# A change to a kernel

A Trainium2 kernel in raw Bass. Each change is traced through the code before it is run; then its result is given, and at the end why.

## The inputs

The reference program's inputs, by name, type and shape:

~~~text
x: float32 [128, 128, 128]
adj: float32 [128, 128, 128]
L0_gnn_W_q: float32 [128, 128]
L0_gnn_W_k: float32 [128, 128]
L0_gnn_W_v: float32 [128, 128]
L0_gnn_W_e: float32 [8, 1]
L0_gnn_W_o: float32 [128, 128]
L1_gnn_w_se: float32 [3, 128]
L1_gnn_b_se: float32 [3]
L1_gnn_conv1_w: float32 [128, 128, 1]
L1_gnn_bn1_g: float32 [128]
L1_gnn_bn1_b: float32 [128]
L1_gnn_bn1_m: float32 [128]
L1_gnn_bn1_v: float32 [128]
L1_gnn_conv2_w: float32 [128, 128, 17]
L1_gnn_bn2_g: float32 [128]
L1_gnn_bn2_b: float32 [128]
L1_gnn_bn2_m: float32 [128]
L1_gnn_bn2_v: float32 [128]
L1_gnn_w_msg: float32 [128, 128]
L1_gnn_b_msg: float32 [128]
L1_gnn_w_ih: float32 [384, 256]
L1_gnn_b_ih: float32 [384]
L1_gnn_w_hh: float32 [384, 128]
L1_gnn_b_hh: float32 [384]
L2_gnn_W_w: float32 [128, 128]
L2_gnn_W_b: float32 [128]
L2_gnn_a_w: float32 [256]
L2_gnn_a_b: float32 [1]
L3_gnn_W: float32 [128, 128]
L3_gnn_a: float32 [4, 64]
~~~

## The kernel

This version passes the check below. Parts that the changes do not touch are left out, as marked.

~~~python
from contextlib import ExitStack
import concourse.bass as bass
from concourse import mybir
F32 = mybir.dt.float32
BF16 = mybir.dt.bfloat16
ALU = mybir.AluOpType
ACT = mybir.ActivationFunctionType
AX = mybir.AxisListType.X
N = 128
GB = 4
W = GB * N
GROUPS = N // GB
H0, D0 = 8, 16
H3, D3 = 4, 32
TAPS, PAD = 17, 8
Q = N // 4
QP = Q + PAD // 2
EPS = 1e-5
NEG0 = -1.0e30
NEG3 = -9.0e15
SLOPE = 0.2
NS = 3
KS = 3 * NS
HC = N + 2
GC = N + H3
DMA = 16
(C_G1, C_B1, C_M1, C_V1, C_G2, C_B2, C_M2, C_V2, C_BIR, C_BIZ, C_BIN, C_BHR, C_BHZ, C_BHN, C_A1, C_A2,
 C_WB) = range(17)
NCOL = 17
R_WE, R_BM, R_WB, R_AB = 0, H0, H0 + N, H0 + 2 * N
NROW = H0 + 2 * N + 1
WQ, WK, WV, WO, W1, WM, WL2, WL2N, WL3, WL3T, WHH = (N * i for i in range(11))
WIC, WIN, WC2 = N * 13, N * 16, N * 19
NMAT = N * (19 + TAPS)
def build(nc, x_n, x_t, adj_n, adj_t, mats, wse, cols, rows, bse, att3, out):
    with ExitStack() as ctx:
        def sb(name, shape, dt=F32):
            return ctx.enter_context(nc.sbuf_tensor(name, shape, dt))
        def ps(name, shape, dt=F32):
            return ctx.enter_context(nc.psum_tensor(name, shape, dt))
        def sem(name):
            return ctx.enter_context(nc.semaphore(name))
        wm = sb("wm", [128, NMAT])
# ... lines 44 to 63 left out
        l3w = sb("l3w", [128, GC])
# ... lines 65 to 70 left out
        xt = [sb(f"xt{p}", [128, W]) for p in range(2)]
# ... lines 72 to 127 left out
        x3 = [sb(f"x3{p}", [128, W]) for p in range(2)]
        x3T = sb("x3T", [128, W])
        h3 = sb("h3", [128, GB, GC])
        z3 = sb("z3", [128, 2, W])
        l3 = sb("l3", [128, 2, W])
        nm3 = sb("nm3", [128, 2, GB])
        e3 = sb("e3", [128, 2, W])
        sum3 = sb("sum3", [128, 2, GB])
        rec3 = sb("rec3", [128, 2, GB])
        p3 = sb("p3", [128, 2, W])
        pT3 = sb("pT3", [128, 2, W])
        o3T = sb("o3T", [128, W])
# ... lines 140 to 145 left out
        S = [ps("S0", [128, W]), ps("S1", [128, W])]
        T = ps("T", [128, W])
        O = ps("O", [128, W])
        M = ps("M", [128, 2, W])
        L = ps("L", [128, 2, W])
# ... lines 151 to 169 left out
        def g(t, b):
            return t[:, b * N:(b + 1) * N]
        def per(t):
            return t.rearrange("p (b n) -> p b n", b=GB)
        def phases(t):
            return t.rearrange("p (b c r) -> p c b r", b=GB, c=4)
        def wide(s):
            return s.unsqueeze(2).broadcast_to([128, GB, N])
        def wait(eng, s, value):
            if isinstance(value, int) and value <= 0:
                return
            eng.wait_ge(s, value)
        def phases_of(t):
            return [not isinstance(t, int) or 0 <= t - d < GROUPS for d in (0, 1, 2, 3, 4, -1)]
        def steps(eng, step):
            for t in range(6):
                step(t // 2, t % 2, phases_of(t))
            with eng.Fori(3, GROUPS // 2 - 1) as k:
                step(k, 0, [True] * 6)
                step(k, 1, [True] * 6)
            for t in range(GROUPS - 2, GROUPS + 4):
                step(t // 2, t % 2, phases_of(t))
        block = ctx.enter_context(nc.Block())
        @block.sync
        def _(sp):
            def load(t, p):
                for dst, src in ((xt, x_t), (an, adj_n), (xn, x_n)):
                    sp.dma_start(dst[p][:, :], src[:, bass.ds(t * W, W)]).then_inc(loaded[p], DMA)
            def load_t(t, p):
                sp.dma_start(at[p][:, :], adj_t[:, bass.ds(t * W, W)]).then_inc(loaded_t[p], DMA)
            def load_t_next(t, p):
                sp.wait_ge(q["num_ps"], t - 1)
                load_t(t, p)
            def load_next(t, p):
                sp.wait_ge(q["v_ps"], t + 1)
                sp.wait_ge(q["res0_done"], t + 1)
                sp.wait_ge(q["mask3_ready"], t + 1)
                load(t + 2, p)
            def store(t, p):
                sp.wait_ge(ln_out[3], t + 1)
                sp.dma_start(out[:, bass.ds(t * W, W)], xo[p][:, :]).then_inc(stored[p], DMA)
            sp.dma_start(wm[:, 0:WIC], mats[:, 0:WIC]).then_inc(q["wload"], DMA)
            load(0, 0)
            sp.dma_start(col[:, :], cols).then_inc(q["wcol"], DMA)
# ... lines 214 to 217 left out
            for h in range(H3):
                for j in range(2):
                    sp.dma_start(att[h * D3:(h + 1) * D3, j * H3 + h:j * H3 + h + 1],
                                 att3[h, j * D3:(j + 1) * D3].rearrange("(d o) -> d o", o=1))\
                        .then_inc(q["wcol"], DMA)
            sp.dma_start(wm[:, WIC:NMAT], mats[:, WIC:NMAT]).then_inc(q["wload"], DMA)
            load(1, 1)
            load_t(0, 0)
# ... lines 226 to 240 left out
            for t in range(GROUPS - 3, GROUPS):
                store(t, t % 2)
            sp.wait_ge(stored[0], DMA * GROUPS // 2)
            sp.wait_ge(stored[1], DMA * GROUPS // 2)
        @block.gpsimd
        def _(pool):
# ... lines 247 to 277 left out
            def rsqrt(i, u):
                pool.wait_ge(ln_aggr[i], u + 1)
                pool.tensor_tensor(veps[i][:, :], meanv[i][:, :, 1], eps4[:, :], ALU.add)\
                    .then_inc(ln_veps[i], 1)
                pool.wait_ge(ln_veps[i], u + 1)
                pool.tensor_tensor(rstd[i][:, :], veps[i][:, :], neghalf[:, :], ALU.pow)\
                    .then_inc(ln_rstd[i], 1)
            def k_heads(s):
                wait(pool, q["qk_ps"], 8 * s)
                pool.wait_ge(q["kT_ready"], s + 1)
                pool.tensor_tensor(kh[:, 0, :], kT[:, :], headm[:, 0:1].broadcast_to([128, W]), ALU.mult)\
                    .then_inc(q["kh_ready"], 1)
            def k_heads_rest(s, heads):
                for h in heads:
                    pool.tensor_scalar(kh[:, h, :], kT[:, :], headm[:, h:h + 1], 1.0, ALU.mult, ALU.mult)\
                        .then_inc(q["kh_ready"], 1)
            def step(k, p, phases_now):
                l0, l1, l2, l3, l3e, ahead = phases_now
                t = 2 * k + p
                m, u = t - 1, t - 2
                if l3e:
                    rsqrt(3, t - 4)
                if l1:
                    pool.wait_ge(q["hp_ready"], m + 1)
                    wait(pool, q["c2_ps"], m)
                    e, o = xs[:, 6:8], xs[:, 4:6]
                    tt = pool.tensor_tensor
                    tt(xs[:, 0:2].rearrange("p y b i -> p (y b i)"), e.rearrange("p y b i -> p (y b i)"),
                       o.rearrange("p y b i -> p (y b i)"), ALU.subtract)
                    tt(xs[:, 2], e[:, 1], o[:, 0], ALU.subtract)
                    tt(xs[:, 3, :, 0:QP - 1], e[:, 0, :, 1:QP], o[:, 1, :, 0:QP - 1], ALU.subtract)\
                        .then_inc(q["x1_ready"], 1)
                    pool.wait_ge(q["x1_ready"], m + 1)
                    x2l = xs[:, 0:6].rearrange("p (k y) b i -> p k y b i", y=2)
                    tt(xd[:, :, :, :], x2l[:, :, 0], x2l[:, :, 1], ALU.subtract)
                    tt(xf[:, :, :, 0:QP - 1], x2l[:, :, 0, :, 1:QP], x2l[:, :, 1, :, 0:QP - 1], ALU.subtract)\
                        .then_inc(q["x2_ready"], 1)
                if l2:
                    rsqrt(2, u)
                if l1:
                    pool.wait_ge(loaded_t[1 - p], (k + p) * DMA)
                    pool.wait_ge(q["em_ready"], m + 1)
                    wait(pool, q["nmp_ps"], m)
                    pool.tensor_tensor(aT[:, :], em[:, :], at[1 - p][:, :], ALU.mult).then_inc(q["aT_done"], 1)
                if l1:
                    pool.wait_ge(q["n_ready"], m + 1)
                    wait(pool, q["y_done"], m)
                    pool.tensor_tensor(dx[:, :], x1T[:, :], nT[:, :], ALU.subtract)
                    pool.tensor_tensor(nx[:, :], x1T[:, :], nT[:, :], ALU.add).then_inc(q["dx_done"], 1)
                if l0:
                    rsqrt(0, t)
                if ahead:
                    k_heads(t + 1)
                    k_heads_rest(t + 1, range(1, 4))
                if l1:
                    rsqrt(1, m)
                if ahead:
                    k_heads_rest(t + 1, range(4, H0))
            k_heads(0)
            k_heads_rest(0, range(1, H0))
            steps(pool, step)
        @block.tensor
        def _(pe):
            mm = nc.tensor.matmul
            pe.wait_ge(q["ones_set"], 1)
            pe.wait_ge(q["wcol"], 12 * DMA)
            pe.wait_ge(q["wload"], 2 * DMA)
            mm(M[:, 0, 0:NROW - 1], ones[0:1, :], row[:, 0:NROW - 1], start=True, stop=True)\
                .then_inc(q["rows_ps"], 1)
            mm(M[0:1, 1, 0:2], col[:, C_WB:C_WB + 1], col[:, C_A1:C_A2 + 1], start=True, stop=True)\
                .then_inc(q["brow_ps"], 1)
            mm(L[:, 0, 0:2], wm[:, WL2N:WL2N + N], col[:, C_A1:C_A2 + 1], start=True, stop=True)
            mm(S[0][:, 0:2 * H3], wm[:, WL3T:WL3T + N], att[:, :], start=True, stop=True).then_inc(q["wa_ps"], 1)
            pe.wait_ge(q["brow_set"], 1)
            mm(S[1][:, 0:2], ones[0:1, :], brow[:, :], start=True, stop=True).then_inc(q["bl2_ps"], 1)
            pe.wait_ge(q["prep"], 1)
            def transpose4(dst, src):
                for b in range(GB):
                    last = nc.tensor.transpose(g(dst, b), g(src, b), ident[:, :])
                return last
            def project(s, p, k):
                pe.wait_ge(loaded[p], (k + 1) * 3 * DMA)
                wait(pe, q["sc_ready"], 8 * s)
                wait(pe, q["pT3_ready"], H3 * (s - 3))
                mm(S[0][:, :], wm[:, WQ:WQ + N], xt[p][:, :], start=True, stop=True).then_inc(q["q_ps"], 1)
                mm(S[1][:, :], wm[:, WK:WK + N], xt[p][:, :], start=True, stop=True).then_inc(q["k_ps"], 1)
            def project_v(s, p):
                wait(pe, q["res0_done"], s)
                for b in range(GB):
                    last = mm(g(T, b), g(xt[p], b), wm[:, WV:WV + N], start=True, stop=True)
                last.then_inc(q["v_ps"], 1)
            def scores(s, h):
                if h == 0:
                    pe.wait_ge(q["mask0_ready"], s + 1)
                    pe.wait_ge(q["qT_ready"], s + 1)
                pe.wait_ge(q["kh_ready"], 8 * s + h + 1)
                wait(pe, q["sc_ready"], 8 * s + h - 1)
                mm(S[h % 2][:, :], identb[:, :], mask0[:, :], start=True, stop=False, skip_group_check=True)
                for b in range(GB):
                    last = mm(g(S[h % 2], b), g(qT, b), g(kh[:, h, :], b), start=False, stop=True,
                              skip_group_check=True)
                last.then_inc(q["qk_ps"], 1)
            def probs_T(s, h):
                pe.wait_ge(q["p_ready"], 8 * s + h + 1)
                wait(pe, q["pT_ready"], 8 * s + h)
                if h == 0:
                    pe.wait_ge(q["v_ready"], s + 1)
                transpose4(T, p0[:, h % 2, :]).then_inc(q["tr_ps"], 1)
            def values(s, h):
                pe.wait_ge(q["pT_ready"], 8 * s + h + 1)
                if h == 0:
                    wait(pe, q["oT_ready"], s)
                r = slice(32 * (h // 2), 32 * (h // 2) + 32)
                for b in range(GB):
                    c = (b * H0 + h) * 32
                    last = mm(O[r, b * N:(b + 1) * N], vpad[:, c:c + 32], g(pT0[:, h % 2, :], b),
                              start=(h % 2 == 0 and b == 0), stop=(h % 2 == 1), skip_group_check=True)
                last.then_inc(q["pv_ps"], 1)
            def project_out(s):
                pe.wait_ge(q["oT_ready"], s + 1)
                for b in range(GB):
                    last = mm(g(T, b), g(oT, b), wm[:, WO:WO + N], start=True, stop=True)
                last.then_inc(q["wo_ps"], 1)
            def tap(t):
                return wm[:, WC2 + t * N:WC2 + (t + 1) * N]
            def products(slot, src, weights, start=False):
                for c, w in enumerate(weights):
                    last = mm(phases(M[:, 1, :])[:, slot], w,
                              src[:, :, c:c + Q], start=(start and c == 0), stop=True, skip_group_check=True)
                return last
            def conv(m, i):
# ... lines 409 to 427 left out
            def gate(bank, j, parts, done, first=True):
                for n, (w, src) in enumerate(parts):
                    last = mm(M[:, bank, :], wm[:, w + j * N:w + (j + 1) * N], src[:, :],
                              start=(first and n == 0), stop=(done is not None and n == len(parts) - 1))
                if done is not None:
                    last.then_inc(q[done], 1)
            def layer1(m, i):
                if i == 0:
                    pe.wait_ge(ln_out[0], m + 1)
                    wait(pe, q["g2_done"], m)
                    transpose4(M[:, 0, :], x1).then_inc(q["x1t_ps"], 1)
                if i == 1:
                    pe.wait_ge(q["x1T_ready"], m + 1)
                    wait(pe, ln_out[1], m)
                    mm(M[:, 1, :], wm[:, W1:W1 + N], x1T[:, :], start=True, stop=True).then_inc(q["c1_ps"], 1)
                    mm(M[0:KS, 0, :], wse_s[:, :], x1T[:, :], start=True, stop=True).then_inc(q["d_ps"], 1)
                if i == 2:
                    pe.wait_ge(q["dd_ready"], m + 1)
                    for b in range(GB):
                        last = mm(g(M[:, 0, :], b), g(x1T, b), wm[:, WM:WM + N], start=True, stop=True)
                    last.then_inc(q["msg_ps"], 1)
                if i == 3:
                    pe.wait_ge(q["lr_done"], m + 1)
                    pe.wait_ge(q["m1_done"], m + 1)
                    for b in range(GB):
                        last = mm(g(M[:, 0, :], b), g(ll, b), g(lr, b), start=True, stop=True)
                    last.then_inc(q["arg_ps"], 1)
                conv(m, i)
                if i == 6:
                    pe.wait_ge(q["aT_done"], m + 1)
                    pe.wait_ge(q["msg_ready"], m + 1)
                    for b in range(GB):
                        last = mm(g(M[:, 0, :], b), g(msg, b), g(aT, b), start=True, stop=True)
                    last.then_inc(q["nmp_ps"], 1)
                if i == 7:
                    pe.wait_ge(q["nmT_ready"], m + 1)
                    gate(0, 0, [(WHH, x1T), (WIN, nmT)], None)
                if i == 8:
                    pe.wait_ge(q["xc_ready"], m + 1)
                    gate(0, 0, [(WIC, xcT)], "r_ps", first=False)
                    gate(1, 1, [(WHH, x1T), (WIN, nmT), (WIC, xcT)], "z_ps")
                if i == 9:
                    pe.wait_ge(q["tr_ready"], m + 1)
                    gate(0, 2, [(WHH, x1T)], "ghn_ps")
                    pe.wait_ge(q["tz_ready"], m + 1)
                    gate(1, 2, [(WIC, xcT), (WIN, nmT)], "gin_ps")
                if i == 12:
                    pe.wait_ge(q["y_done"], m + 1)
                    transpose4(M[:, 1, :], yT).then_inc(q["yt_ps"], 1)
            def layer2(u, i, p):
                if i == 0:
                    pe.wait_ge(ln_out[1], u + 1)
                    wait(pe, q["r3_done"], u - 1)
                    transpose4(L[:, 0, :], x2).then_inc(q["x2t_ps"], 1)
                if i == 1:
                    pe.wait_ge(q["x2T_ready"], u + 1)
                    for b in range(GB):
                        c = (b % 2) * HC
                        last = mm(L[:, b // 2, c:c + HC], g(x2T, b), l2w[:, :], start=True, stop=True)
                    last.then_inc(q["h2_ps"], 1)
                if i == 3:
                    pe.wait_ge(q["hg_done"], u + 1)
                    for b in range(GB):
                        c = (b % 2) * HC
                        last = mm(L[:, b // 2, c:c + HC], g(at[p], b), hg[:, b, :], start=True, stop=True)
                    last.then_inc(q["num_ps"], 1)
            def layer3(t, u, i, p, l0, l2):
                if i == 4:
                    pe.wait_ge(ln_out[2], u + 1)
                    if l2:
                        pe.wait_ge(q["r2_done"], u + 2)
                    else:
                        pe.wait_ge(q["r3_done"], u)
                    transpose4(L[:, 0, :], x3[p]).then_inc(q["x3t_ps"], 1)
                if i == 5:
                    pe.wait_ge(q["x3T_ready"], u + 1)
                    for b in range(GB):
                        c = (b % 2) * GC
                        last = mm(L[:, b // 2, c:c + GC], g(x3T, b), l3w[:, :], start=True, stop=True)
                    last.then_inc(q["h3_ps"], 1)
                if 6 <= i < 6 + H3:
                    h = i - 6
                    if h == 0:
                        pe.wait_ge(q["h3_ready"], u + 1)
                        pe.wait_ge(q["mask3_kept"], u + 1)
                    else:
                        pe.wait_ge(q["z3_ready"], H3 * u + h)
                    mm(L[:, 0, :], wa2b[:, h, :], x3T[:, :], start=True, stop=False)
                    mm(L[:, 0, :], identb[:, :], mask3_late[:, :], start=False, stop=True)\
                        .then_inc(q["e3_ps"], 1)
                if 8 <= i < 8 + H3:
                    h = i - 8
                    pe.wait_ge(q["p3_ready"], H3 * u + h + 1)
                    if l0 and h == 0:
                        pe.wait_ge(q["sc_ready"], H0 * t + H0)
                    if h >= 2:
                        pe.wait_ge(q["pT3_ready"], H3 * u + h - 1)
                    transpose4(S[h % 2], p3[:, h % 2, :]).then_inc(q["tr3_ps"], 1)
                if 9 <= i < 9 + H3:
                    h = i - 9
                    pe.wait_ge(q["pT3_ready"], H3 * u + h + 1)
                    for b in range(GB):
                        last = mm(L[32 * h:32 * h + 32, 1, b * N:(b + 1) * N], h3[:, b, h * D3:(h + 1) * D3],
                                  g(pT3[:, h % 2, :], b), start=(b == 0), stop=True, skip_group_check=True)
                    last.then_inc(q["pv3_ps"], 1)
            def layer3_out(u):
                pe.wait_ge(q["o3T_ready"], u + 1)
                pe.wait_ge(q["z3_ready"], H3 * u + H3)
                transpose4(L[:, 0, :], o3T).then_inc(q["o3n_ps"], 1)
            def step(k, p, phases_now):
                l0, l1, l2, l3, l3e, ahead = phases_now
                t = 2 * k + p
                for i in range(SLOTS):
                    if l0:
                        if 0 <= i < H0:
                            scores(t, i)
                        if 0 <= i - 2 < H0:
                            probs_T(t, i - 2)
                    if l1:
                        layer1(t - 1, i)
                    if l0:
                        if 0 <= i - 3 < H0:
                            values(t, i - 3)
                        if i == H0 + 3:
                            project_out(t)
                    if l2:
                        layer2(t - 2, i, p)
                    if l3:
                        layer3(t, t - 3, i, 1 - p, l0, l2)
                        if i == SLOTS - 1:
                            layer3_out(t - 3)
                    if ahead:
                        if i == SLOTS - 2:
                            project(t + 1, 1 - p, k + p)
                        if i == SLOTS - 1:
                            project_v(t + 1, 1 - p)
            project(0, 0, 0)
            project_v(0, 0)
            steps(pe, step)
        @block.scalar
        def _(act):
            fn = nc.scalar.activation
            def project(s):
                act.wait_ge(q["q_ps"], s + 1)
                wait(act, q["qk_ps"], 8 * s)
                fn(qT[:, :], S[0][:, :], ACT.Copy, scale=float(D0) ** -0.5).then_inc(q["qT_ready"], 1)
                act.wait_ge(q["k_ps"], s + 1)
                wait(act, q["kh_ready"], 8 * s)
                fn(kT[:, :], S[1][:, :], ACT.Copy).then_inc(q["kT_ready"], 1)
            def project_v(s):
                act.wait_ge(q["v_ps"], s + 1)
                wait(act, q["pv_ps"], 8 * s)
                src = T[:, :].rearrange("p (m e d) -> p m e d", e=2, d=D0)
                dst = vpad[:, :].rearrange("p (m e f d) -> p m e f d", e=2, f=2, d=D0)
                fn(dst[:, :, 0, 0, :], src[:, :, 0, :], ACT.Copy)
                fn(dst[:, :, 1, 1, :], src[:, :, 1, :], ACT.Copy).then_inc(q["v_ready"], 1)
            def exps(s, h):
                act.wait_ge(q["nm_ready"], 8 * s + h + 1)
                wait(act, q["p_ready"], 8 * s + h - 1)
                for b in range(GB):
                    last = fn(g(e0[:, h % 2, :], b), g(sc0[:, h % 2, :], b), ACT.Exp, bias=nm0[:, h % 2, b:b + 1],
                              accum_out=sum0[:, h % 2, b:b + 1])
                last.then_inc(q["exp_done"], 1)
            def probs_T(s, h):
                act.wait_ge(q["tr_ps"], 8 * s + h + 1)
                wait(act, q["pv_ps"], 8 * s + h - 1)
                fn(pT0[:, h % 2, :], T[:, :], ACT.Copy).then_inc(q["pT_ready"], 1)
            def layer1(m, i):
                if i == 0:
                    act.wait_ge(q["x1t_ps"], m + 1)
                    wait(act, q["y_done"], m)
                    fn(x1T[:, :], M[:, 0, :], ACT.Copy).then_inc(q["x1T_ready"], 1)
                if i == 1:
                    act.wait_ge(q["c1_ps"], m + 1)
                    wait(act, q["c2_ps"], m)
                    fn(xs[:, 4:8, :, PAD // 4:PAD // 4 + Q],
                       phases(M[:, 1, :]), ACT.Relu, bias=bnb[:, 0:1], scale=bns[:, 0:1])\
                        .then_inc(q["hp_ready"], 1)
                    act.wait_ge(q["d_ps"], m + 1)
                    wait(act, q["lr_done"], m)
                    fn(dd[:, :], M[0:KS, 0, :], ACT.Identity, bias=bse_s[:, :]).then_inc(q["dd_ready"], 1)
                if i == 2:
                    act.wait_ge(q["dd_ready"], m + 1)
                    fn(sql[:, :], dd[:, :], ACT.Square, scale=sel[:, 2:3], bias=sel[:, 1:2])
                    fn(sqr[:, :], dd[:, :], ACT.Square, scale=sel[:, 1:2], bias=sel[:, 2:3])\
                        .then_inc(q["sq_ready"], 1)
                    act.wait_ge(q["m1_done"], m + 1)
                    wait(act, q["nmp_ps"], m)
                    fn(msg[:, :], m1[:, :], ACT.Relu).then_inc(q["msg_ready"], 1)
                if i == 3:
                    act.wait_ge(q["arg_ps"], m + 1)
                    wait(act, q["aT_done"], m)
                    fn(em[:, :], M[:, 0, :], ACT.Exp).then_inc(q["em_ready"], 1)
                if i == 6:
                    act.wait_ge(q["nmp_ps"], m + 1)
                    wait(act, q["gin_ps"], m)
                    fn(nmT[:, :], M[:, 0, :], ACT.Copy).then_inc(q["nmT_ready"], 1)
                if i == 7:
                    act.wait_ge(q["u_done"], m + 1)
                    fn(xcT[:, :], u1[:, :], ACT.Relu, bias=bnb[:, 1:2]).then_inc(q["xc_ready"], 1)
                if i == 8:
                    act.wait_ge(q["r_ps"], m + 1)
                    wait(act, q["rr_done"], m)
                    fn(tr[:, :], M[:, 0, :], ACT.Tanh, bias=gb[:, 0:1], scale=0.5).then_inc(q["tr_ready"], 1)
                    act.wait_ge(q["z_ps"], m + 1)
                    wait(act, q["zd_done"], m)
                    fn(tz[:, :], M[:, 1, :], ACT.Tanh, bias=gb[:, 1:2], scale=0.5).then_inc(q["tz_ready"], 1)
                if i == 10:
                    act.wait_ge(q["g2_done"], m + 1)
                    wait(act, q["dx_done"], m)
                    fn(nT[:, :], g2[:, :], ACT.Tanh, bias=col[:, C_BIN:C_BIN + 1]).then_inc(q["n_ready"], 1)
            def layer2(u, i):
                if i == 0:
                    act.wait_ge(q["x2t_ps"], u + 1)
                    wait(act, q["h2_ps"], u)
                    fn(x2T[:, :], L[:, 0, :], ACT.Copy).then_inc(q["x2T_ready"], 1)
                if i == 1:
                    act.wait_ge(q["hb_done"], u + 1)
                    wait(act, q["wr_done"], u)
                    fn(eg[:, :, :], h2[:, :, N:HC], ACT.Exp).then_inc(q["eg_ready"], 1)
            def layer3(u, i):
                if i == 4:
                    act.wait_ge(q["x3t_ps"], u + 1)
                    wait(act, q["e3_ps"], H3 * u)
                    fn(x3T[:, :], L[:, 0, :], ACT.Copy).then_inc(q["x3T_ready"], 1)
                if i == 5:
                    act.wait_ge(q["h3_ps"], u + 1)
                    wait(act, q["pv3_ps"], H3 * u)
                    fn(h3[:, :, :].rearrange("p (a b) c -> p a (b c)", a=2), L[:, 0:2, 0:2 * GC], ACT.Copy)\
                        .then_inc(q["h3_ready"], 1)
                if 8 <= i < 8 + H3:
                    h = i - 8
                    act.wait_ge(q["tr3_ps"], H3 * u + h + 1)
                    wait(act, q["pv3_ps"], H3 * u + h - 1)
                    fn(pT3[:, h % 2, :], S[h % 2][:, :], ACT.Copy).then_inc(q["pT3_ready"], 1)
                if 6 <= i < 6 + H3:
                    h = i - 6
                    if h == 0:
                        act.wait_ge(q["h3_ready"], u + 1)
                    act.wait_ge(q["e3_ps"], H3 * u + h + 1)
                    wait(act, q["l3_done"], H3 * u + h - 1)
                    for b in range(GB):
                        last = fn(g(z3[:, h % 2, :], b), g(L[:, 0, :], b), ACT.Identity,
                                  bias=h3[:, b, N + h:N + h + 1])
                    last.then_inc(q["z3_ready"], 1)
                if 7 <= i < 7 + H3:
                    h = i - 7
                    act.wait_ge(q["nm3_ready"], H3 * u + h + 1)
                    wait(act, q["p3_ready"], H3 * u + h - 1)
                    for b in range(GB):
                        last = fn(g(e3[:, h % 2, :], b), g(l3[:, h % 2, :], b), ACT.Exp,
                                  bias=nm3[:, h % 2, b:b + 1], accum_out=sum3[:, h % 2, b:b + 1])
                    last.then_inc(q["exp3_done"], 1)
            act.wait_ge(q["prep"], 1)
            def step(k, p, phases_now):
                l0, l1, l2, l3, l3e, ahead = phases_now
                t = 2 * k + p
                for i in range(SLOTS):
                    if l0:
                        if 0 <= i - 1 < H0:
                            exps(t, i - 1)
                        if 0 <= i - 2 < H0:
                            probs_T(t, i - 2)
                        if i == H0 + 3:
                            act.wait_ge(q["pv_ps"], 8 * t + 8)
                            wait(act, q["wo_ps"], t)
                            fn(oT[:, :], O[:, :], ACT.Copy).then_inc(q["oT_ready"], 1)
                    if l1:
                        layer1(t - 1, i)
                    if l2:
                        layer2(t - 2, i)
                    if l3:
                        layer3(t - 3, i)
                        if i == SLOTS - 2:
                            act.wait_ge(q["pv3_ps"], H3 * (t - 3) + H3)
                            wait(act, q["o3n_ps"], t - 3)
                            fn(o3T[:, :], L[:, 1, :], ACT.Copy).then_inc(q["o3T_ready"], 1)
                    if ahead:
                        if i == SLOTS - 2:
                            project(t + 1)
                        if i == SLOTS - 1:
                            project_v(t + 1)
            project(0)
# ... lines 711 to 713 left out
        def _(dve):
# ... lines 715 to 754 left out
            def layer_norm(i, u, src):
                for b in range(GB):
                    last = v.bn_stats(stats[i][:, b, :], g(src, b))
                last.then_inc(ln_stats[i], 1)
                dve.wait_ge(q["prep"], 1)
                dve.wait_ge(ln_stats[i], u + 1)
                for b in range(GB):
                    last = v.bn_aggr(meanv[i][:, b, :], stats[i][:, b, :])
                last.then_inc(ln_aggr[i], 1)
            def layer_norm_end(i, u, src, dst):
                dve.wait_ge(ln_rstd[i], u + 1)
                dve.wait_ge(ln_aggr[i], u + 1)
                for b in range(GB):
                    last = v.tensor_scalar(g(dst, b), g(src, b), meanv[i][:, b, 0:1], rstd[i][:, b:b + 1],
                                           ALU.subtract, ALU.mult)
                last.then_inc(ln_out[i], 1)
            def masks(s, p, k):
                dve.wait_ge(loaded[p], (k + 1) * 3 * DMA)
                wait(dve, q["qk_ps"], 8 * s)
                v.tensor_scalar(mask0[:, :], an[p][:, :], 0.0, NEG0, ALU.is_equal, ALU.mult)\
                    .then_inc(q["mask0_ready"], 1)
            def masks3(s, p):
                wait(dve, q["mask3_kept"], s - 1)
                v.tensor_scalar(mask3[p][:, :], an[p][:, :], 0.0, NEG3, ALU.is_le, ALU.mult)\
                    .then_inc(q["mask3_ready"], 1)
            def keep_mask3(u, p):
                dve.wait_ge(q["mask3_ready"], u + 1)
                wait(dve, q["e3_ps"], H3 * u)
                v.tensor_copy(mask3_late[:, :], mask3[p][:, :]).then_inc(q["mask3_kept"], 1)
            def scores(s, h, p):
                dve.wait_ge(q["qk_ps"], 8 * s + h + 1)
                wait(dve, q["exp_done"], 8 * s + h - 1)
                v.scalar_tensor_tensor(out=sc0[:, h % 2, :], in0=an[p][:, :], scalar=we[:, h:h + 1],
                                       in1=S[h % 2][:, :], op0=ALU.mult, op1=ALU.add).then_inc(q["sc_ready"], 1)
                dve.wait_ge(q["sc_ready"], 8 * s + h + 1)
                v.tensor_reduce(nm0[:, h % 2, :], per(sc0[:, h % 2, :]), AX, ALU.max, negate=True)\
                    .then_inc(q["nm_ready"], 1)
            def norm(s, h):
                dve.wait_ge(q["exp_done"], 8 * s + h + 1)
                v.reciprocal(rec0[:, h % 2, :], sum0[:, h % 2, :]).then_inc(q["rec_done"], 1)
                dve.wait_ge(q["rec_done"], 8 * s + h + 1)
                wait(dve, q["tr_ps"], 8 * s + h - 1)
                v.tensor_tensor(per(p0[:, h % 2, :]), per(e0[:, h % 2, :]), wide(rec0[:, h % 2, :]), ALU.mult)\
                    .then_inc(q["p_ready"], 1)
            def front_end(s, p):
                dve.wait_ge(q["wo_ps"], s + 1)
                wait(dve, ln_out[0], s)
                v.tensor_tensor(r0[:, :], T[:, :], xn[p][:, :], ALU.add).then_inc(q["res0_done"], 1)
                dve.wait_ge(q["res0_done"], s + 1)
                layer_norm(0, s, r0)
            def layer1(m, i):
# ... lines 806 to 862 left out
                    layer_norm(1, m, M[:, 1, :])
                if i == 13:
                    wait(dve, q["x2t_ps"], m)
                    wait(dve, q["r2_done"], m)
                    layer_norm_end(1, m, M[:, 1, :], x2)
            def layer2(u, i, p):
                if i == 1:
                    dve.wait_ge(q["h2_ps"], u + 1)
                    wait(dve, q["hg_done"], u)
                    for a in range(2):
                        last = v.tensor_tensor(h2[:, 2 * a:2 * a + 2, :],
                                               L[:, a, 0:2 * HC].rearrange("p (b c) -> p b c", c=HC),
                                               bl2.unsqueeze(1).broadcast_to([128, 2, HC]), ALU.add)
                    last.then_inc(q["hb_done"], 1)
                if i == 2:
                    dve.wait_ge(q["hb_done"], u + 1)
                    dve.wait_ge(q["eg_ready"], u + 1)
                    wait(dve, q["num_ps"], u)
                    v.tensor_tensor(hg[:, :, 0:N], h2[:, :, 0:N], wide(eg[:, :, 1]), ALU.mult)
                    v.tensor_copy(hg[:, :, N:HC], eg[:, :, 1:2].broadcast_to([128, GB, 2])).then_inc(q["hg_done"], 1)
                if i == 3:
                    num = L[:, 0:2, 0:2 * HC].rearrange("p a (b c) -> p a b c", c=HC)
                    dve.wait_ge(q["num_ps"], u + 1)
                    v.tensor_tensor(dn[:, :].rearrange("p (a b) -> p a b", a=2), num[:, :, :, N],
                                    eg[:, :, 0].rearrange("p (a b) -> p a b", a=2), ALU.mult)\
                        .then_inc(q["dn_done"], 1)
                    dve.wait_ge(q["dn_done"], u + 1)
                    v.reciprocal(rdn[:, :], dn[:, :]).then_inc(q["rdn_done"], 1)
                    dve.wait_ge(q["rdn_done"], u + 1)
                    v.tensor_tensor(wr[:, :], rdn[:, :], eg[:, :, 0], ALU.mult).then_inc(q["wr_done"], 1)
                    dve.wait_ge(q["wr_done"], u + 1)
                    dve.wait_ge(ln_out[1], u + 1)
                    wait(dve, ln_out[2], u)
                    for b in range(GB):
                        last = v.scalar_tensor_tensor(out=g(r2, b), in0=num[:, b // 2, b % 2, 0:N],
                                                      scalar=wr[:, b:b + 1], in1=g(x2, b),
                                                      op0=ALU.mult, op1=ALU.add)
                    last.then_inc(q["r2_done"], 1)
                    dve.wait_ge(q["r2_done"], u + 1)
                    layer_norm(2, u, r2)
                if i == 4:
                    wait(dve, q["x3t_ps"], u - 1)
                    wait(dve, q["r3_done"], u - 1)
                    layer_norm_end(2, u, r2, x3[p])
            def layer3(u, i):
                if 7 <= i < 7 + H3:
                    h = i - 7
                    dve.wait_ge(q["exp3_done"], H3 * u + h + 1)
                    v.reciprocal(rec3[:, h % 2, :], sum3[:, h % 2, :]).then_inc(q["rec3_done"], 1)
                    dve.wait_ge(q["rec3_done"], H3 * u + h + 1)
                    wait(dve, q["tr3_ps"], H3 * u + h - 1)
                    v.tensor_tensor(per(p3[:, h % 2, :]), per(e3[:, h % 2, :]), wide(rec3[:, h % 2, :]),
                                    ALU.mult).then_inc(q["p3_ready"], 1)
                if 6 <= i < 6 + H3:
                    h = i - 6
                    dve.wait_ge(q["z3_ready"], H3 * u + h + 1)
                    wait(dve, q["exp3_done"], H3 * u + h - 1)
                    v.scalar_tensor_tensor(out=l3[:, h % 2, :], in0=z3[:, h % 2, :], scalar=SLOPE,
                                           in1=z3[:, h % 2, :], op0=ALU.mult, op1=ALU.max)\
                        .then_inc(q["l3_done"], 1)
                    dve.wait_ge(q["l3_done"], H3 * u + h + 1)
                    v.tensor_reduce(nm3[:, h % 2, :], per(l3[:, h % 2, :]), AX, ALU.max, negate=True)\
                        .then_inc(q["nm3_ready"], 1)
            def layer3_end(u, p, k):
                dve.wait_ge(q["o3n_ps"], u + 1)
                dve.wait_ge(ln_out[2], u + 1)
                wait(dve, ln_out[3], u)
                v.tensor_tensor(r3[:, :], L[:, 0, :], x3[p][:, :], ALU.add).then_inc(q["r3_done"], 1)
                dve.wait_ge(q["r3_done"], u + 1)
                layer_norm(3, u, r3)
            def step(k, p, phases_now):
                l0, l1, l2, l3, l3e, ahead = phases_now
                t = 2 * k + p
                for i in range(SLOTS):
                    if l0:
                        if 0 <= i < H0:
                            scores(t, i, p)
                        if 0 <= i - 1 < H0:
                            norm(t, i - 1)
                    if l3e:
                        if i == 0:
                            layer3_end(t - 4, p, k)
                        if i == 1:
                            wait(dve, stored[p], (k - 2) * DMA)
                            layer_norm_end(3, t - 4, r3, xo[p])
                    if l1:
                        layer1(t - 1, i)
                    if l2:
                        layer2(t - 2, i, p)
                    if l3:
                        layer3(t - 3, i)
                    if ahead and i == H0 + 2:
                        masks(t + 1, 1 - p, k + p)
                    if l0:
                        if i == H0 + 3:
                            front_end(t, p)
                        if i == H0 + 4:
                            wait(dve, q["x1t_ps"], t)
                            layer_norm_end(0, t, r0, x1)
                            masks3(t, p)
                    if l2 and i == H0 + 3:
                        keep_mask3(t - 2, p)
            masks(0, 0, 0)
            steps(dve, step)
SLOTS = 14
def kernel(**inputs):
# ... lines 969 to 998 left out
    args = [nc.dram_tensor(f"in_{n}", a.shape, F32, kind="ExternalInput").ap() for n, a in arrays.items()]
    out = nc.dram_tensor("out_x", (N, N * N), F32, kind="ExternalOutput").ap()
# ... lines 1001 to 1004 left out
~~~

## The check

Each version is built for the chip and then run in the instruction-level simulator with its race detector on. The run must end, and the outputs must be finite and agree with the reference within bounds. A version can fail by a data race, a semaphore race, a deadlock, NaN or inf, wrong values, a read of memory that it has not written, or a refusal by the build. The simulator fills memory that was never written with NaN and refuses most reads of bytes that still belong to an earlier tile. The race detector takes semaphore waits and drains, with what follows from them, as order. Queue order serves between TensorE's matmuls and transposes, except in the row-tile case below; on another engine it does not order a compute instruction's write after an earlier compute instruction's read, whatever the distance. It also counts as data races, when nothing orders them, two engines on one PSUM bank and 32-partition quadrant, reads included; two matmuls from different row tiles of one tiling mode into one bank and quadrant; and two Pool instructions in which different Q7 cores both read or both write the same 16 partitions, the cores being counted from each operand's start partition. A wait on an engine's compute instruction covers its earlier compute instructions. Most reads of SBUF or PSUM bytes last written under another tensor's name are refused, padding included.

## Change 1, to the kernel above

~~~diff
--- before.py
+++ after.py
@@ -328,11 +328,11 @@
                     rsqrt(0, t)
                 if ahead:
                     k_heads(t + 1)
-                    k_heads_rest(t + 1, range(1, 4))
+                    k_heads_rest(t + 1, range(1, 2))
                 if l1:
                     rsqrt(1, m)
                 if ahead:
-                    k_heads_rest(t + 1, range(4, H0))
+                    k_heads_rest(t + 1, range(2, H0))
             k_heads(0)
             k_heads_rest(0, range(1, H0))
             steps(pool, step)
@@ -358,8 +358,9 @@
             def project(s, p, k):
                 pe.wait_ge(loaded[p], (k + 1) * 3 * DMA)
                 wait(pe, q["sc_ready"], 8 * s)
+                wait(pe, q["pT3_ready"], H3 * (s - 3) - 1)
+                mm(S[0][:, :], wm[:, WQ:WQ + N], xt[p][:, :], start=True, stop=True).then_inc(q["q_ps"], 1)
                 wait(pe, q["pT3_ready"], H3 * (s - 3))
-                mm(S[0][:, :], wm[:, WQ:WQ + N], xt[p][:, :], start=True, stop=True).then_inc(q["q_ps"], 1)
                 mm(S[1][:, :], wm[:, WK:WK + N], xt[p][:, :], start=True, stop=True).then_inc(q["k_ps"], 1)
             def project_v(s, p):
                 wait(pe, q["res0_done"], s)
@@ -382,11 +383,13 @@
                 wait(pe, q["pT_ready"], 8 * s + h)
                 if h == 0:
                     pe.wait_ge(q["v_ready"], s + 1)
+                    wait(pe, q["h3_ready"], s - 2)
                 transpose4(T, p0[:, h % 2, :]).then_inc(q["tr_ps"], 1)
             def values(s, h):
                 pe.wait_ge(q["pT_ready"], 8 * s + h + 1)
                 if h == 0:
                     wait(pe, q["oT_ready"], s)
+                    wait(pe, q["h3_ready"], s - 2)
                 r = slice(32 * (h // 2), 32 * (h // 2) + 32)
                 for b in range(GB):
                     c = (b * H0 + h) * 32
@@ -475,46 +478,52 @@
                     pe.wait_ge(q["y_done"], m + 1)
                     transpose4(M[:, 1, :], yT).then_inc(q["yt_ps"], 1)
             def layer2(u, i, p):
-                if i == 0:
+                if i == 1:
                     pe.wait_ge(ln_out[1], u + 1)
                     wait(pe, q["r3_done"], u - 1)
                     transpose4(L[:, 0, :], x2).then_inc(q["x2t_ps"], 1)
-                if i == 1:
+                if i == 2:
                     pe.wait_ge(q["x2T_ready"], u + 1)
                     for b in range(GB):
                         c = (b % 2) * HC
                         last = mm(L[:, b // 2, c:c + HC], g(x2T, b), l2w[:, :], start=True, stop=True)
                     last.then_inc(q["h2_ps"], 1)
-                if i == 3:
+                if i == 4:
                     pe.wait_ge(q["hg_done"], u + 1)
                     for b in range(GB):
                         c = (b % 2) * HC
                         last = mm(L[:, b // 2, c:c + HC], g(at[p], b), hg[:, b, :], start=True, stop=True)
                     last.then_inc(q["num_ps"], 1)
             def layer3(t, u, i, p, l0, l2):
-                if i == 4:
+                if i == 0:
                     pe.wait_ge(ln_out[2], u + 1)
-                    if l2:
-                        pe.wait_ge(q["r2_done"], u + 2)
+                    if l0:
+                        pe.wait_ge(q["v_ready"], t + 1)
                     else:
-                        pe.wait_ge(q["r3_done"], u)
-                    transpose4(L[:, 0, :], x3[p]).then_inc(q["x3t_ps"], 1)
-                if i == 5:
+                        pe.wait_ge(q["res0_done"], GROUPS)
+                    transpose4(T, x3[p]).then_inc(q["x3t_ps"], 1)
+                if i == 1:
                     pe.wait_ge(q["x3T_ready"], u + 1)
+                    wait(pe, q["oT_ready"], min(t, GROUPS) if isinstance(t, int) else t)
                     for b in range(GB):
-                        c = (b % 2) * GC
-                        last = mm(L[:, b // 2, c:c + GC], g(x3T, b), l3w[:, :], start=True, stop=True)
+                        dst = O[:, b * GC:(b + 1) * GC] if b < GB - 1 else T[:, 0:GC]
+                        last = mm(dst, g(x3T, b), l3w[:, :], start=True, stop=True)
                     last.then_inc(q["h3_ps"], 1)
-                if 6 <= i < 6 + H3:
-                    h = i - 6
+                if 5 <= i < 5 + H3:
+                    h = i - 5
                     if h == 0:
                         pe.wait_ge(q["h3_ready"], u + 1)
+                        if l2:
+                            pe.wait_ge(q["r2_done"], u + 2)
+                        else:
+                            pe.wait_ge(q["r3_done"], u)
                         pe.wait_ge(q["mask3_kept"], u + 1)
                     else:
                         pe.wait_ge(q["z3_ready"], H3 * u + h)
                     mm(L[:, 0, :], wa2b[:, h, :], x3T[:, :], start=True, stop=False)
                     mm(L[:, 0, :], identb[:, :], mask3_late[:, :], start=False, stop=True)\
                         .then_inc(q["e3_ps"], 1)
+            def layer3_T(t, u, i, l0):
                 if 8 <= i < 8 + H3:
                     h = i - 8
                     pe.wait_ge(q["p3_ready"], H3 * u + h + 1)
@@ -541,26 +550,27 @@
                     if l0:
                         if 0 <= i < H0:
                             scores(t, i)
-                        if 0 <= i - 2 < H0:
-                            probs_T(t, i - 2)
+                        if 0 <= i - 3 < H0:
+                            values(t, i - 3)
+                    if l3:
+                        layer3(t, t - 3, i, 1 - p, l0, l2)
                     if l1:
                         layer1(t - 1, i)
-                    if l0:
-                        if 0 <= i - 3 < H0:
-                            values(t, i - 3)
-                        if i == H0 + 3:
-                            project_out(t)
                     if l2:
                         layer2(t - 2, i, p)
+                    if l0 and 0 <= i - 2 < H0:
+                        probs_T(t, i - 2)
+                    if l0 and i == H0 + 3:
+                        project_out(t)
                     if l3:
-                        layer3(t, t - 3, i, 1 - p, l0, l2)
-                        if i == SLOTS - 1:
-                            layer3_out(t - 3)
+                        layer3_T(t, t - 3, i, l0)
                     if ahead:
                         if i == SLOTS - 2:
                             project(t + 1, 1 - p, k + p)
                         if i == SLOTS - 1:
                             project_v(t + 1, 1 - p)
+                    if l3 and i == SLOTS - 1:
+                        layer3_out(t - 3)
             project(0, 0, 0)
             project_v(0, 0)
             steps(pe, step)
@@ -637,31 +647,34 @@
                     wait(act, q["dx_done"], m)
                     fn(nT[:, :], g2[:, :], ACT.Tanh, bias=col[:, C_BIN:C_BIN + 1]).then_inc(q["n_ready"], 1)
             def layer2(u, i):
-                if i == 0:
+                if i == 1:
                     act.wait_ge(q["x2t_ps"], u + 1)
                     wait(act, q["h2_ps"], u)
                     fn(x2T[:, :], L[:, 0, :], ACT.Copy).then_inc(q["x2T_ready"], 1)
-                if i == 1:
+                if i == 2:
                     act.wait_ge(q["hb_done"], u + 1)
                     wait(act, q["wr_done"], u)
                     fn(eg[:, :, :], h2[:, :, N:HC], ACT.Exp).then_inc(q["eg_ready"], 1)
             def layer3(u, i):
-                if i == 4:
+                if i == 0:
                     act.wait_ge(q["x3t_ps"], u + 1)
                     wait(act, q["e3_ps"], H3 * u)
-                    fn(x3T[:, :], L[:, 0, :], ACT.Copy).then_inc(q["x3T_ready"], 1)
-                if i == 5:
+                    fn(x3T[:, :], T[:, :], ACT.Copy).then_inc(q["x3T_ready"], 1)
+                if i == 1:
                     act.wait_ge(q["h3_ps"], u + 1)
                     wait(act, q["pv3_ps"], H3 * u)
-                    fn(h3[:, :, :].rearrange("p (a b) c -> p a (b c)", a=2), L[:, 0:2, 0:2 * GC], ACT.Copy)\
-                        .then_inc(q["h3_ready"], 1)
-                if 8 <= i < 8 + H3:
-                    h = i - 8
-                    act.wait_ge(q["tr3_ps"], H3 * u + h + 1)
-                    wait(act, q["pv3_ps"], H3 * u + h - 1)
-                    fn(pT3[:, h % 2, :], S[h % 2][:, :], ACT.Copy).then_inc(q["pT3_ready"], 1)
+                    fn(h3[:, 0:GB - 1, :].rearrange("p b c -> p (b c)"), O[:, 0:(GB - 1) * GC], ACT.Copy)
+                    fn(h3[:, GB - 1, :], T[:, 0:GC], ACT.Copy).then_inc(q["h3_ready"], 1)
                 if 6 <= i < 6 + H3:
                     h = i - 6
+                    act.wait_ge(q["nm3_ready"], H3 * u + h + 1)
+                    wait(act, q["p3_ready"], H3 * u + h - 1)
+                    for b in range(GB):
+                        last = fn(g(e3[:, h % 2, :], b), g(l3[:, h % 2, :], b), ACT.Exp,
+                                  bias=nm3[:, h % 2, b:b + 1], accum_out=sum3[:, h % 2, b:b + 1])
+                    last.then_inc(q["exp3_done"], 1)
+                if 5 <= i < 5 + H3:
+                    h = i - 5
                     if h == 0:
                         act.wait_ge(q["h3_ready"], u + 1)
                     act.wait_ge(q["e3_ps"], H3 * u + h + 1)
@@ -670,14 +683,11 @@
                         last = fn(g(z3[:, h % 2, :], b), g(L[:, 0, :], b), ACT.Identity,
                                   bias=h3[:, b, N + h:N + h + 1])
                     last.then_inc(q["z3_ready"], 1)
-                if 7 <= i < 7 + H3:
-                    h = i - 7
-                    act.wait_ge(q["nm3_ready"], H3 * u + h + 1)
-                    wait(act, q["p3_ready"], H3 * u + h - 1)
-                    for b in range(GB):
-                        last = fn(g(e3[:, h % 2, :], b), g(l3[:, h % 2, :], b), ACT.Exp,
-                                  bias=nm3[:, h % 2, b:b + 1], accum_out=sum3[:, h % 2, b:b + 1])
-                    last.then_inc(q["exp3_done"], 1)
+                if 8 <= i < 8 + H3:
+                    h = i - 8
+                    act.wait_ge(q["tr3_ps"], H3 * u + h + 1)
+                    wait(act, q["pv3_ps"], H3 * u + h - 1)
+                    fn(pT3[:, h % 2, :], S[h % 2][:, :], ACT.Copy).then_inc(q["pT3_ready"], 1)
             act.wait_ge(q["prep"], 1)
             def step(k, p, phases_now):
                 l0, l1, l2, l3, l3e, ahead = phases_now
@@ -686,22 +696,22 @@
                     if l0:
                         if 0 <= i - 1 < H0:
                             exps(t, i - 1)
-                        if 0 <= i - 2 < H0:
-                            probs_T(t, i - 2)
                         if i == H0 + 3:
                             act.wait_ge(q["pv_ps"], 8 * t + 8)
                             wait(act, q["wo_ps"], t)
                             fn(oT[:, :], O[:, :], ACT.Copy).then_inc(q["oT_ready"], 1)
+                    if l3:
+                        layer3(t - 3, i)
                     if l1:
                         layer1(t - 1, i)
                     if l2:
                         layer2(t - 2, i)
-                    if l3:
-                        layer3(t - 3, i)
-                        if i == SLOTS - 2:
-                            act.wait_ge(q["pv3_ps"], H3 * (t - 3) + H3)
-                            wait(act, q["o3n_ps"], t - 3)
-                            fn(o3T[:, :], L[:, 1, :], ACT.Copy).then_inc(q["o3T_ready"], 1)
+                    if l0 and 0 <= i - 2 < H0:
+                        probs_T(t, i - 2)
+                    if l3 and i == SLOTS - 1:
+                        act.wait_ge(q["pv3_ps"], H3 * (t - 3) + H3)
+                        wait(act, q["o3n_ps"], t - 3)
+                        fn(o3T[:, :], L[:, 1, :], ACT.Copy).then_inc(q["o3T_ready"], 1)
                     if ahead:
                         if i == SLOTS - 2:
                             project(t + 1)
@@ -866,7 +876,7 @@
                     wait(dve, q["r2_done"], m)
                     layer_norm_end(1, m, M[:, 1, :], x2)
             def layer2(u, i, p):
-                if i == 1:
+                if i == 2:
                     dve.wait_ge(q["h2_ps"], u + 1)
                     wait(dve, q["hg_done"], u)
                     for a in range(2):
@@ -874,13 +884,13 @@
                                                L[:, a, 0:2 * HC].rearrange("p (b c) -> p b c", c=HC),
                                                bl2.unsqueeze(1).broadcast_to([128, 2, HC]), ALU.add)
                     last.then_inc(q["hb_done"], 1)
-                if i == 2:
+                if i == 3:
                     dve.wait_ge(q["hb_done"], u + 1)
                     dve.wait_ge(q["eg_ready"], u + 1)
                     wait(dve, q["num_ps"], u)
                     v.tensor_tensor(hg[:, :, 0:N], h2[:, :, 0:N], wide(eg[:, :, 1]), ALU.mult)
                     v.tensor_copy(hg[:, :, N:HC], eg[:, :, 1:2].broadcast_to([128, GB, 2])).then_inc(q["hg_done"], 1)
-                if i == 3:
+                if i == 4:
                     num = L[:, 0:2, 0:2 * HC].rearrange("p a (b c) -> p a b c", c=HC)
                     dve.wait_ge(q["num_ps"], u + 1)
                     v.tensor_tensor(dn[:, :].rearrange("p (a b) -> p a b", a=2), num[:, :, :, N],
@@ -900,7 +910,7 @@
                     last.then_inc(q["r2_done"], 1)
                     dve.wait_ge(q["r2_done"], u + 1)
                     layer_norm(2, u, r2)
-                if i == 4:
+                if i == 5:
                     wait(dve, q["x3t_ps"], u - 1)
                     wait(dve, q["r3_done"], u - 1)
                     layer_norm_end(2, u, r2, x3[p])
@@ -913,8 +923,8 @@
                     wait(dve, q["tr3_ps"], H3 * u + h - 1)
                     v.tensor_tensor(per(p3[:, h % 2, :]), per(e3[:, h % 2, :]), wide(rec3[:, h % 2, :]),
                                     ALU.mult).then_inc(q["p3_ready"], 1)
-                if 6 <= i < 6 + H3:
-                    h = i - 6
+                if 5 <= i < 5 + H3:
+                    h = i - 5
                     dve.wait_ge(q["z3_ready"], H3 * u + h + 1)
                     wait(dve, q["exp3_done"], H3 * u + h - 1)
                     v.scalar_tensor_tensor(out=l3[:, h % 2, :], in0=z3[:, h % 2, :], scalar=SLOPE,
@@ -934,11 +944,8 @@
                 l0, l1, l2, l3, l3e, ahead = phases_now
                 t = 2 * k + p
                 for i in range(SLOTS):
-                    if l0:
-                        if 0 <= i < H0:
-                            scores(t, i, p)
-                        if 0 <= i - 1 < H0:
-                            norm(t, i - 1)
+                    if l0 and 0 <= i < H0:
+                        scores(t, i, p)
                     if l3e:
                         if i == 0:
                             layer3_end(t - 4, p, k)
@@ -951,6 +958,8 @@
                         layer2(t - 2, i, p)
                     if l3:
                         layer3(t - 3, i)
+                    if l0 and 0 <= i - 1 < H0:
+                        norm(t, i - 1)
                     if ahead and i == H0 + 2:
                         masks(t + 1, 1 - p, k + p)
                     if l0:
~~~

### Trace

1. Hunks in order.
- Pool `step`: the split of `k_heads_rest` moves from 1..3 / 4..7 to 1 / 2..7 (`kh`, `kh_ready`).
- PE `project`: the wait on `pT3_ready` is split per bank, S[0] then S[1].
- PE `probs_T`, `values`: h = 0 also waits `h3_ready`.
- PE `layer2`: slots 0, 1, 3 become 1, 2, 4 (L).
- PE `layer3`: the x3 transpose goes to T at slot 0, the h3 products to O and T at slot 1, e3 to slots 5..8. `layer3_T` is split off.
- PE `step`: reordered; `layer3_out` goes after `project_v`.
- ACT `layer2`, `layer3`, `step`: slots follow; x3T is copied from T, h3 from O and T; the o3T copy moves to slot 13.
- DVE: layer2 slots +1, l3/nm3 at 5..8, `norm` after layer3.

2. Pool heads. h = 0, then 1, then 2..7: `kh_ready` still rises in head order, eight per group. `k_heads` waits `q["qk_ps"], 8 * s`, so old kh readers are finished. Between the parts stands `rsqrt(1, m)`, which needs the DVE's `ln_aggr[1]` of this step. Next-step scores alone need heads 2..7, so nothing for that rsqrt depends on them. Closed.

3. `project(s)`, s = t+1, u = t-3. The first wait is 4(t-2)-1 = 4u+3: the h = 2 copy, last reader of S[0], is done. The second is 4u+4: h = 3 has left S[1]. At s = 3 the first value is -1 and skipped, with no earlier layer 3. At s = 4 it is 3, met in step 3. The counts are right.

4. T at slot 0: who still reads it? In step t, `project_v(t)` filled T late in step t-1 and ACT read it for vpad. `pe.wait_ge(q["v_ready"], t + 1)` covers both ACT copies, the increment being on the later one. That project_v itself waited `res0_done`, so the DVE read is over as well. In the tail (t = 32, 33, 34) no project_v follows t = 31, so the last layer-0 reader is front_end(31): `res0_done >= GROUPS` covers it. For t = 33, T was also read by the h3 copy of step 32; the PE passed `h3_ready >= u + 1` in slot 5 of that step. Closed.

5. T and O at slot 1. `x3T_ready >= u + 1` frees T before `T[:, 0:GC]` is written. Up to t = 32, O was last read by the oT copy of step t-1: `oT_ready >= t` is the right count (t = 3 needs 3), and min(t, 32) can be met in the tail; for t = 33 and 34 O was last read by the h3 copy of step t-1, and the PE passed `h3_ready >= u + 1` in slot 5 of that step. Width: 3 × 132 = 396 fp32 in O, under 512, and 132 in T. Each product has start and stop in one instruction. A later start clears bits of its bank, not data, by the Trainium skill's PSUM page, so the earlier blocks survive. ACT then reads 396 contiguous columns into `h3[:, 0:3]`, which is contiguous, and 132 into `h3[:, 3]`.

6. Can layer 0 overwrite these before ACT has read them? probs_T(t, 0) sits at slot 2 with `h3_ready >= t - 2`, which is u + 1; values(t, 0) at slot 3 has the same. The increment is on the second h3 copy and covers the first. At t = 2 the value is 0 and skipped, rightly, layer 3 starting at t = 3. In values, `start` at h = 0, b = 0 clears the bank's bits in its quadrant; b = 1..3 find them clear and overwrite, so old h3 data is not added. Heads 2, 4, 6 do the same for other quadrants. Closed.

7. x3T and h3 buffers. ACT waits `e3_ps, H3 * u` before x3T: all e3 products of u-1, and on the in-order PE its h3 products, are finished. Before h3 it waits `pv3_ps, H3 * u`. ACT's own bias reads of old h3 also need an order: pv3 h = 3 waited the last pT3, which stands after the last z3 in ACT's queue, so they are covered.

8. Bank L. x2t at slot 1 writes L[:, 0] after `r3_done >= u - 1` with u = t-2, that is r3 of t-4, the reader of o3n; L[:, 1] was released by the o3T copy that layer3_out waited for. h2 waits x2T, num waits hg_done. e3 h = 0 now carries `r2_done >= u + 2`, layer 2's last L read in this step. At t = 34 no layer 2 runs and `r3_done >= 31` covers o3n of u = 30. pv3 into L[:, 1] comes later on the same queue. layer3_out still waits `z3_ready` and `o3T_ready`. Closed.

9. x3 pair. The DVE writes x3 of t-2 at slot 5 after `x3t_ps` and `r3_done` of at least t-3, so both readers of the group two earlier are done. The PE reads x3 of t-3 after `ln_out[2] >= u + 1`, written in step t-1.

10. Layer-3 softmax buffers. At ACT slot 6+h the exp waits `p3_ready` for h-2, covering e3 and sum3. DVE l3 h waits `exp3_done` for h-2, whose exp had waited nm3 of h-2; so both ACT's and the DVE's own reads of l3 and nm3 precede the rewrite. z3 waits `l3_done` for h-2. rec3 h = 2 follows exp h = 2, which waited p3 of h = 0. Closed. `norm` moved, but its waits are untouched, and exps still wait p_ready of h-2.

11. Deadlock, slot by slot. ACT slot 0: x3t needs PE slot 0, which needs only step t-1. PE 1 needs ACT 0. ACT 1's h3 copy needs PE 1. PE 2's h2 needs x2T from ACT 1; DVE 2 needs PE 2; ACT 2's eg needs hb from DVE 2; DVE 3's hg needs ACT 2; PE 4's num needs DVE 3; DVE 4's r2 needs PE 4; PE 5's e3 needs r2 from DVE 4; ACT 5, DVE 5, then ACT 6's exp. DVE 5's `layer_norm_end(2)` needs Pool's rsqrt(2), which stands behind `hp_ready` (ACT 1) and an earlier c2_ps. No cycle.

12. ACT 8, with pT3 now before layer1(8): does PE 8 need anything later in ACT 8? values(5) needs pT of ACT 7, e3 h = 3 needs z3 h = 2 from ACT 7, layer1(8) needs xc from ACT 7, probs_T(6) needs p of DVE 7 and pT of ACT 7, tr3 h = 0 needs p3 and sc_ready of DVE 7. It does not. PE 9 needs tr and tz of ACT 8, probs_T(7) needs norm(7) at DVE 8, and ACT 9's exp needs nm3 of DVE 8. Slot 13: project_v needs res0 (DVE 11), ACT's o3T needs pv3 of PE 12, then ACT takes v_ps, and layer3_out takes o3T. This terminates.

13. conv and DVE layer1 are partly left out; their waits inside a slot are not checked. On the DVE layer1 now precedes norm, and on the PE layer1 precedes probs_T, which moves both the same way.

14. Remaining: S[0] and S[1] for tr3 keep their waits; at[p] for num moves one slot and `num_ps` still follows `aT_done` of that group. The new waits use semaphores with a single incrementing engine each. ACT and PE may use O and T, and the new operands are fp32.

15. Nothing found fails. The riskiest new access is the h3 product into O and T between layer-0 groups; `wait(pe, q["oT_ready"], ...)` before it and the `h3_ready, s - 2` waits after it close both ends. What remains is a wait in the unprinted layer-1 lines. The forecast is a pass.

Verdict before the run: it passes the check (chance of passing: 87 in 100).

### Result

The version passed the check.

## Why change 1 passed

A near version failed with a data race:

~~~text
PsumBankConflict: PSUM bank conflict (core 0): PE WRITE(T) and the earlier DVE READ(T) both use PSUM bank 2, partitions 0-31, and nothing orders them: the earlier instruction is DVE instruction #3889 and engine PE is only synchronized with DVE instructions through #3888.
Prior Instruction I-8636 : DVE TensorTensor wait:S[ln_out0]>=31 out=[dt.float32@r0_set:[[512, 128], [1, 512]]] in=[dt.float32@T_set:[[512, 128], [1, 512]], dt.float32@xn1_set:[[512, 128], [1, 512]]] op=AluOpType.add  update:S[res0_done]++1
[cut]
~~~

From that version to this one:

~~~diff
--- before.py
+++ after.py
@@ -500,4 +500,6 @@
                     if l0:
                         pe.wait_ge(q["v_ready"], t + 1)
+                    else:
+                        pe.wait_ge(q["res0_done"], GROUPS)
                     transpose4(T, x3[p]).then_inc(q["x3t_ps"], 1)
                 if i == 1:
~~~

Layer 3 now transposes x3 into T, a bank that layer 0 also uses. While layer 0 runs, `pe.wait_ge(q["v_ready"], t + 1)` covers the last project_v, and that product had itself waited `res0_done`. In the tail no project_v follows, because `ahead` is false from t = 31 on. The last reader of T is then front_end(31), and only `pe.wait_ge(q["res0_done"], GROUPS)` in the else branch orders the transpose after it.

The near version lacks that branch. Its message names a DVE TensorTensor reading T and xn1 with `S[ln_out0]>=31`; that is front_end(31), which raises `res0_done` to 32 = GROUPS. PE was synchronized only through #3888, one instruction short of #3889. The PE write is not printed; it is likely `transpose4(T, x3[p])` of t = 32, since layer1's wait on `ln_out[0]` comes after layer3 in slot 0.

The original put this transpose in `L[:, 0, :]`, so T had no such writer in the tail. The deciding rule, from the check and the message, is that two engines on one PSUM bank and quadrant must be ordered; the Trainium skill's PSUM page also calls such a collision a hardware error.

The trace in hindsight. The forecast was right. Step 4 decided it: it named front_end(31) as the last layer-0 reader of T and `res0_done >= GROUPS` as its cover, which is the line the near version lacked. Step 2 is false in "Next-step scores alone need heads 2..7": ACT's project also has `wait(act, q["kh_ready"], 8 * s)` before it rewrites kT, so project(t+2) needs all eight heads of group t+1. No cycle follows from that, as this wait comes in the next step. Step 13 left the unprinted waits of conv and DVE layer1 unchecked; the pass settles for the simulator that they do not deadlock or race with the new slot order. Step 15 ranked the h3 products as riskiest; no run shows those waits removed (not run).

To carry over. When a pipeline stage moves into a PSUM bank borrowed from another stage, check the drain steps separately: find the last reader of the bank once the lending stage has stopped, and the wait that covers it.
